# A change to a kernel

A Trainium2 kernel in raw Bass. Each change is traced through the code before it is run; then its result is given, and at the end why.

## The inputs

The reference program's inputs, by name, type and shape:

~~~text
r_dense_features: float32 [2048, 128]
ids: int32 [2048, 26]
tbl_0: float32 [1000, 128]
tbl_1: float32 [1000, 128]
tbl_2: float32 [1000, 128]
tbl_3: float32 [1000, 128]
tbl_4: float32 [1250, 128]
tbl_5: float32 [1250, 128]
tbl_6: float32 [125000, 128]
tbl_7: float32 [1000, 128]
tbl_8: float32 [1000, 128]
tbl_9: float32 [1000, 128]
tbl_10: float32 [1250, 128]
tbl_11: float32 [12500, 128]
tbl_12: float32 [1000, 128]
tbl_13: float32 [1000, 128]
tbl_14: float32 [1250, 128]
tbl_15: float32 [12500, 128]
tbl_16: float32 [1250, 128]
tbl_17: float32 [1000, 128]
tbl_18: float32 [1250, 128]
tbl_19: float32 [1000, 128]
tbl_20: float32 [1250, 128]
tbl_21: float32 [12500, 128]
tbl_22: float32 [1250, 128]
tbl_23: float32 [1000, 128]
tbl_24: float32 [1000, 128]
tbl_25: float32 [12500, 128]
W_top1: float32 [607, 512]
b_top1: float32 [512]
W_top2: float32 [512, 256]
b_top2: float32 [256]
W_top3: float32 [256, 1]
~~~

## The kernel

This version passes the check below.

~~~python
import concourse.bass as bass
from concourse import mybir
from contextlib import ExitStack
P = 128
D = 128
BATCH = 2048
TURNS = 8
SPAN = 2 * P
TABLES = 26
VECTORS = TABLES + 1
LOOKUP_TABLES = [0, 1, 2, 3, 7, 8, 9, 12, 13, 17]
LOOKUPS = len(LOOKUP_TABLES)
BLOCKS = 8
HOTS = 3
COUPLES = -(-LOOKUPS // 2)
BANK_LOADS = [len(range(n, COUPLES, 2)) for n in range(2)]
GATHER_TABLES = [t for t in range(TABLES) if t not in LOOKUP_TABLES]
GATHERS = len(GATHER_TABLES)
SLOT_VECTOR = [0] + [1 + t for t in GATHER_TABLES + LOOKUP_TABLES]
PACK = 4
PACKS = -(-GATHERS // PACK)
QUADS = 4
ROWS = P // QUADS
WIDE = 32
PAIRS, IN_BANK = 16, 8
PLACE_SAMPLE = [64 * (p // 64) + 32 * (p % 2) + p % 64 // 2 for p in range(P)]
HEIGHT = [2, 5, 8, 11, 14, 18, 20, 24, 26]
TRIPLES = len(HEIGHT)
OFFSET = [sum(HEIGHT[:t]) for t in range(TRIPLES)]
assert sum(HEIGHT) == P
COLS = 3
TERMS = COLS + 1
HIDDEN1, HIDDEN2 = 512, 256
CHUNKS1, CHUNKS2 = HIDDEN1 // P, HIDDEN2 // P
STEPS = CHUNKS1 + CHUNKS2 + 1
MID = LOOKUPS - 3
ITEMS = LOOKUPS + TERMS
RAW = 4
SPLIT_ORDER = list(range(RAW, LOOKUPS)) + list(range(RAW)) + list(range(LOOKUPS, ITEMS))
SPLIT_AT = [SPLIT_ORDER.index(n) for n in range(ITEMS)]
def build(nc, dense_t, gather_ids, lookup_ids, gather_tables, lookup_tables, w_terms, b1, w2, b2, w3, out):
    fp32, f32r, i32 = mybir.dt.float32, mybir.dt.float32r, mybir.dt.int32
    ACT = mybir.ActivationFunctionType
    ALU = mybir.AluOpType
    with ExitStack() as ctx:
        def sbuf(name, shape, dtype=fp32, stack=ctx):
            return stack.enter_context(nc.sbuf_tensor(name, shape, dtype))
        def psum(name, shape):
            return ctx.enter_context(nc.psum_tensor(name, shape, fp32))
        def sem(name):
            return ctx.enter_context(nc.semaphore(name))
        w1_high = sbuf("w1_high", [P, TERMS, HIDDEN1], f32r)
        with ExitStack() as early:
            raw_w = sbuf("raw_w", [P, TERMS + 1, HIDDEN1], stack=early)
        w1_low = sbuf("w1_low", [P, TERMS, HIDDEN1], f32r)
        h1 = sbuf("h1", [P, CHUNKS1, SPAN])
        terms_high = sbuf("terms_high", [P, 2, TERMS, P], f32r)
        terms_low = sbuf("terms_low", [P, 2, TERMS, P], f32r)
        h2 = sbuf("h2", [P, CHUNKS2, SPAN])
        gsb = sbuf("gsb", [P, VECTORS, P])
        idx = sbuf("idx", [P, 2 * TURNS, GATHERS], i32)
        ids = [sbuf(f"ids{n}", [P, 2, SPAN], i32) for n in range(2)]
        rows = [sbuf(f"rows{b}", [P, GATHERS, D]) for b in range(2)]
        vecT = sbuf("vecT", [P, SPAN, WIDE])
        terms = sbuf("terms", [P, 2, TERMS, P])
        y = sbuf("y", [1, SPAN])
        w2s = sbuf("w2s", [P, CHUNKS1, HIDDEN2])
        w3s = sbuf("w3s", [P, CHUNKS2])
        b1s = sbuf("b1s", [P, CHUNKS1])
        b2s = sbuf("b2s", [P, CHUNKS2])
        ident = sbuf("ident", [P, P])
        table_high = [sbuf(f"table_high{t}", [P, BLOCKS, D], f32r) for t in range(LOOKUPS)]
        with ExitStack() as early:
            raw_table = [sbuf(f"raw_table{t}", [P, BLOCKS, D], stack=early) for t in range(LOOKUPS)]
        table_low = [sbuf(f"table_low{t}", [P, BLOCKS, D], f32r) for t in range(LOOKUPS)]
        onehot = [sbuf(f"onehot{n}", [P, BLOCKS, SPAN], f32r) for n in range(HOTS)]
        row_number = sbuf("row_number", [P, BLOCKS])
        psI = [psum(f"psI{n}", [P, 2, SPAN]) for n in range(2)]
        psT = psum("psT", [P, 2, 512])
        psG = psum("psG", [P, 2, 512])
        psM = psum("psM", [P, 2, 512])
        idx_in = sem("idx_in")
        ids_in = [sem(f"ids_in{n}") for n in range(2)]
        dense_in = sem("dense_in")
        gathered = [[sem(f"gathered{b}_{k}") for k in range(PACKS)] for b in range(2)]
        constants_in = sem("constants_in")
        rest_zeroed = sem("rest_zeroed")
        item_in = [sem(f"item_in{n}") for n in range(ITEMS)]
        ident_zeroed = sem("ident_zeroed")
        ident_ready = sem("ident_ready")
        row_number_ready = sem("row_number_ready")
        w_dense_ready = sem("w_dense_ready")
        item_high = sem("item_high")
        raw_in_bank = sem("raw_in_bank")
        item_low = sem("item_low")
        ids_spread = [sem(f"ids_spread{n}") for n in range(2)]
        onehot_ready = sem("onehot_ready")
        looked_up = sem("looked_up")
        lookup_moved = sem("lookup_moved")
        dense_moved = sem("dense_moved")
        pack_ready = sem("pack_ready")
        scalar_packs = sem("scalar_packs")
        vector_packs = sem("vector_packs")
        gram_ready = sem("gram_ready")
        scalar_gram = sem("scalar_gram")
        vector_gram = sem("vector_gram")
        spread_in = [sem(f"spread_in{b}") for b in range(2)]
        high_ready = sem("high_ready")
        low_ready = sem("low_ready")
        mlp_ready = sem("mlp_ready")
        mlp_moved = sem("mlp_moved")
        y_stored = sem("y_stored")
        SPREAD = 16 * TRIPLES
        SP_TRIPLES = 5
        block = ctx.enter_context(nc.Block())
        def pack_slots(k):
            return min(PACK, GATHERS - k * PACK)
        V_PACKS = [[], list(range(1, PACKS, 2))]
        S_PACKS = [[k for k in range(PACKS) if k not in V_PACKS[b]] for b in range(2)]
        def pack_moved(turn, b, k):
            if k in V_PACKS[b]:
                each = [len(v) for v in V_PACKS]
                return vector_packs, turn * sum(each) + b * each[0] + V_PACKS[b].index(k) + 1
            each = [len(s) for s in S_PACKS]
            return scalar_packs, turn * sum(each) + b * each[0] + S_PACKS[b].index(k) + 1
        def pack_bank(b, k):
            return psT[:, k % 2, :] if b else psG[:, k % 2, :]
        def gram_banks(r):
            return psG if r else psT
        def item(n):
            if n < LOOKUPS:
                return raw_table[n][:, :, :], table_high[n][:, :, :], table_low[n][:, :, :]
            j = n - LOOKUPS
            return raw_w[:, j, :], w1_high[:, j, :], w1_low[:, j, :]
        def load_table(queue, n):
            queue.dma_start(raw_table[n][:, :, :].rearrange("p k d -> p (k d)"), lookup_tables[n])\
                 .then_inc(item_in[n], 16)
        def spread_triple(queue, b, t):
            flat = "p j s -> p (j s)"
            queue.dma_start(terms[OFFSET[t]:OFFSET[t] + HEIGHT[t], b, 0:COLS, :].rearrange(flat),
                            gsb[ROWS * b:ROWS * b + HEIGHT[t], COLS * t:COLS * (t + 1), :].rearrange(flat))\
                 .then_inc(spread_in[b], 16)
        @block.sync
        def _(sp):
            def load_ids(turn, q, first=False):
                if q >= 2 or not first:
                    sp.wait_ge(ids_spread[q % 2], turn * BANK_LOADS[q % 2] + q // 2)
                n = min(2, LOOKUPS - 2 * q)
                sp.dma_start(ids[q % 2][:, 0:n, :],
                             lookup_ids[turn:turn + 1, 2 * q:2 * q + n, :].to_broadcast([P, n, SPAN]))\
                  .then_inc(ids_in[q % 2], 16)
            def load_dense(turn):
                sp.dma_start(terms[:, :, COLS, :],
                             dense_t[:, turn * SPAN:(turn + 1) * SPAN].rearrange("d (b s) -> d b s", b=2))\
                  .then_inc(dense_in, 16)
            def spread(turn, b, triples=TRIPLES):
                sp.wait_ge(scalar_gram, turn * 4 + 2 * b + 2)
                sp.wait_ge(vector_gram, turn * 4 + 2 * b + 2)
                for t in range(triples):
                    spread_triple(sp, b, t)
            load_ids(0, 0, True)
            sp.dma_start(idx[:, :, :], gather_ids).then_inc(idx_in, 16)
            load_table(sp, 0)
            load_ids(0, 1, True)
            for n in range(2, 6):
                load_table(sp, n)
            load_ids(0, 2)
            load_table(sp, 6)
            load_table(sp, 7)
            load_ids(0, 3)
            load_table(sp, 8)
            load_table(sp, 9)
            load_dense(0)
            for j in range(TERMS):
                sp.dma_start(raw_w[:, j, :], w_terms[:, j, :]).then_inc(item_in[LOOKUPS + j], 16)
            sp.dma_start(raw_w[:, TERMS, :], w_terms[:, TERMS, :]).then_inc(item_in[ITEMS - 1], 16)
            load_ids(0, 4)
            sp.dma_start(w2s[:, :, :], w2.rearrange("(k p) n -> p k n", p=P)).then_inc(constants_in, 16)
            sp.dma_start(w3s[:, :], w3).then_inc(constants_in, 16)
            sp.dma_start(b1s[:, :], b1).then_inc(constants_in, 16)
            sp.dma_start(b2s[:, :], b2).then_inc(constants_in, 16)
            load_ids(1, 1)
            load_ids(1, 0)
            def ids_and_spreads(turn, more):
                if more:
                    load_ids(turn + 1, 0)
                    load_ids(turn + 1, 3)
                    load_ids(turn + 1, 2)
                spread(turn, 0)
                if more:
                    load_ids(turn + 1, 4)
                spread(turn, 1, TRIPLES if more else SP_TRIPLES)
            def one_turn(turn, more):
                if more:
                    load_ids(turn + 1, 1)
                sp.wait_ge(low_ready, turn * 2)
                load_dense(turn)
                ids_and_spreads(turn, more)
            load_ids(1, 3)
            load_ids(1, 2)
            spread(0, 0)
            load_ids(1, 4)
            spread(0, 1)
            for turn in range(1, TURNS):
                one_turn(turn, turn < TURNS - 1)
        @block.gpsimd
        def _(pool):
            pool.memset(ident[:, :], 0.0).then_inc(ident_zeroed, 1)
            pool.iota(row_number[:, :], pattern=[[1, BLOCKS]], base=0, channel_multiplier=BLOCKS,
                      allow_small_or_imprecise_dtypes=True)\
                .then_inc(row_number_ready, 1)
            pool.wait_ge(ident_zeroed, 1)
            pool.affine_select(out=ident[:, :], in_=ident[:, :], compare_op=ALU.not_equal, fill=1.0,
                               base=0, pattern=[[-1, P]], channel_multiplier=1).then_inc(ident_ready, 1)
            def split_weights():
                for n in range(LOOKUPS, ITEMS):
                    raw, high, low = item(n)
                    pool.wait_ge(item_high, SPLIT_AT[n] + 1)
                    pool.wait_ge(item_low, SPLIT_AT[n])
                    pool.tensor_tensor(low, raw, high.bitcast(fp32), ALU.subtract).then_inc(item_low, 1)
            pool.wait_ge(idx_in, 16)
            for turn in range(TURNS):
                if turn == 1:
                    pool.wait_ge(item_in[ITEMS - 1], 2 * 16)
                    pool.tensor_tensor(raw_w[:, COLS, :], raw_w[:, COLS, :], raw_w[:, TERMS, :], ALU.add)\
                        .then_inc(w_dense_ready, 1)
                for b in range(2):
                    for s, table in enumerate(gather_tables):
                        k = s // PACK
                        if (turn, b, s) == (1, 0, 3 * PACK):
                            split_weights()
                        if turn and s % PACK == 0:
                            pool.wait_ge(pack_ready, (turn - 1) * (2 * PACKS) + b * PACKS + k + 1)
                        pool.indirect_dma_start(
                            out=rows[b][:, s, :], out_offset=None, in_=table,
                            in_offset=bass.IndirectOffsetOnAxis(ap=idx[:, 2 * turn + b, s:s + 1], axis=0),
                        ).then_inc(gathered[b][k], 16)
        @block.tensor
        def _(pe):
            def look_up(turn, u, first=False):
                if u >= 2:
                    pe.wait_ge(lookup_moved, turn * LOOKUPS + u - 1)
                elif not first:
                    pe.wait_ge(scalar_gram, turn * 4 - 1)
                    pe.wait_ge(vector_gram, turn * 4 - 1)
                if first and u < RAW:
                    pe.wait_ge(item_in[u], 16)
                elif first:
                    pe.wait_ge(item_low, SPLIT_AT[u] + 1)
                pe.wait_ge(onehot_ready, turn * LOOKUPS + u + 1)
                o = psT[:, u % 2, 0:SPAN]
                for k in range(BLOCKS):
                    hot = onehot[u % HOTS][:, k, :]
                    if first and u < RAW:
                        last = pe.matmul(o, raw_table[u][:, k, :], hot.bitcast(fp32),
                                         start=k == 0, stop=k == BLOCKS - 1)
                        continue
                    pe.matmul(o, table_high[u][:, k, :], hot, start=k == 0, stop=False)
                    last = pe.matmul(o, table_low[u][:, k, :], hot, start=False, stop=k == BLOCKS - 1)
                last.then_inc(looked_up, 1)
            def transpose(turn, b, k, first=False):
                pe.wait_ge(gathered[b][k], (turn + 1) * (16 * pack_slots(k)))
                if k >= 2:
                    pe.wait_ge(*pack_moved(turn, b, k - 2))
                elif b == 1:
                    pe.wait_ge(scalar_gram, turn * 4 + 1)
                    pe.wait_ge(vector_gram, turn * 4 + 1)
                elif not first:
                    pe.wait_ge(scalar_gram, turn * 4)
                    pe.wait_ge(vector_gram, turn * 4)
                for s in range(pack_slots(k)):
                    last = pe.transpose(pack_bank(b, k)[:, s * P:(s + 1) * P], rows[b][:, k * PACK + s, :], ident[:, :])
                last.then_inc(pack_ready, 1)
            def gram_ready_to_go(turn, b):
                for k in range(max(0, PACKS - 3), PACKS):
                    pe.wait_ge(*pack_moved(turn, b, k))
                if b == 0:
                    pe.wait_ge(lookup_moved, turn * LOOKUPS + LOOKUPS)
                    pe.wait_ge(dense_moved, turn + 1)
                else:
                    pe.wait_ge(scalar_gram, turn * 4 + 2)
                    pe.wait_ge(vector_gram, turn * 4 + 2)
            def gram(b):
                for r in range(2):
                    for i in range(PAIRS):
                        h, g = divmod(i, IN_BANK)
                        for t in range(2):
                            at = b * P + 64 * t + 2 * (PAIRS * r + i)
                            last = pe.matmul(gram_banks(r)[64 * t:64 * t + 64, h, g * 2 * VECTORS:(g + 1) * 2 * VECTORS],
                                             vecT[:, at:at + 2, :].rearrange("d s v -> d (s v)"),
                                             vecT[:, at:at + 2, 0:VECTORS], start=True, stop=True)
                    last.then_inc(gram_ready, 1)
            def layer1(m, c):
                if c == 0:
                    pe.wait_ge(high_ready, m * 2 + 2)
                    pe.wait_ge(mlp_moved, m * STEPS)
                    pe.wait_ge(item_low, ITEMS)
                    pe.wait_ge(constants_in, 16 * 4)
                elif c >= 2:
                    pe.wait_ge(mlp_moved, m * STEPS + c - 1)
                w = slice(c * P, (c + 1) * P)
                o = psM[:, c % 2, 0:SPAN]
                for j in range(TERMS):
                    pe.matmul(o, w1_high[:, j, w], terms_high[:, :, j, :], start=j == 0, stop=False)
                    pe.matmul(o, w1_low[:, j, w], terms_high[:, :, j, :], start=False, stop=False)
                if c == 0:
                    pe.wait_ge(low_ready, m * 2 + 2)
                for j in range(TERMS):
                    last = pe.matmul(o, w1_high[:, j, w], terms_low[:, :, j, :], start=False, stop=j == TERMS - 1)
                last.then_inc(mlp_ready, 1)
            def layer2(m, c, chunks):
                pe.wait_ge(mlp_moved, m * STEPS + max(chunks[-1] + 1, CHUNKS1 - 1 + c))
                for k in chunks:
                    last = pe.matmul(psM[:, c % 2, 0:SPAN], w2s[:, k, c * P:(c + 1) * P], h1[:, k, :],
                                     start=k == 0, stop=k == CHUNKS1 - 1)
                if chunks[-1] == CHUNKS1 - 1:
                    last.then_inc(mlp_ready, 1)
            def layer3(m):
                for k in range(CHUNKS2):
                    pe.wait_ge(mlp_moved, m * STEPS + CHUNKS1 + k + 1)
                    last = pe.matmul(psM[0:1, 0, 0:SPAN], w3s[:, k:k + 1], h2[:, k, :],
                                     start=k == 0, stop=k == CHUNKS2 - 1)
                last.then_inc(mlp_ready, 1)
            pe.wait_ge(ident_ready, 1)
            def lookups_and_packs(turn, first=False):
                for u in range(MID):
                    look_up(turn, u, first)
                transpose(turn, 0, 0, first)
                transpose(turn, 0, 1, first)
                look_up(turn, MID, first)
                for k in range(2, PACKS):
                    transpose(turn, 0, k)
                for u in range(MID + 1, LOOKUPS):
                    look_up(turn, u, first)
            pe.wait_ge(rest_zeroed, 1)
            lookups_and_packs(0, True)
            gram_ready_to_go(0, 0)
            gram(0)
            for k in range(PACKS):
                transpose(0, 1, k)
            gram_ready_to_go(0, 1)
            gram(1)
            pe.wait_ge(item_low, LOOKUPS)
            FIRST, SECOND = range(CHUNKS1 // 2), range(CHUNKS1 // 2, CHUNKS1)
            with pe.Fori(1, TURNS) as turn:
                lookups_and_packs(turn)
                layer1(turn - 1, 0)
                gram_ready_to_go(turn, 0)
                gram(0)
                for c in range(1, CHUNKS1):
                    layer1(turn - 1, c)
                transpose(turn, 1, 0)
                transpose(turn, 1, 1)
                layer2(turn - 1, 0, FIRST)
                for k in range(2, PACKS):
                    transpose(turn, 1, k)
                layer2(turn - 1, 0, SECOND)
                layer2(turn - 1, 1, range(CHUNKS1))
                gram_ready_to_go(turn, 1)
                gram(1)
                layer3(turn - 1)
            last_turn = TURNS - 1
            for c in range(CHUNKS1):
                layer1(last_turn, c)
            pe.wait_ge(mlp_moved, last_turn * STEPS + CHUNKS1)
            for c in range(CHUNKS2):
                layer2(last_turn, c, range(CHUNKS1))
            layer3(last_turn)
        def move_gram(move, b, r, q):
            at = ROWS * q + PAIRS * r
            y = q % 2 * VECTORS
            return move(gsb[ROWS * b:ROWS * b + VECTORS, :, at:at + PAIRS].rearrange("f v (h g) -> f v h g", h=2),
                        gram_banks(r)[ROWS * q:ROWS * q + VECTORS, :, 0:IN_BANK * 2 * VECTORS]
                        .rearrange("f h (g w) -> f w h g", w=2 * VECTORS)[:, y:y + VECTORS, :, :])
        def pack_places(b, k):
            n = pack_slots(k)
            return (vecT[:, b * P:(b + 1) * P, 1 + k * PACK:1 + k * PACK + n],
                    pack_bank(b, k)[:, 0:n * P].rearrange("d (s p) -> d p s", s=n))
        @block.vector
        def _(dve):
            def make_onehot(turn, u, first=False):
                n = u // 2 % 2
                dve.wait_ge(ids_spread[n], turn * BANK_LOADS[n] + u // 4 + 1)
                if u >= HOTS:
                    dve.wait_ge(looked_up, turn * LOOKUPS + u - HOTS + 1)
                elif not first:
                    dve.wait_ge(looked_up, turn * LOOKUPS - ((LOOKUPS - 1 - u) % HOTS))
                dve.tensor_tensor(onehot[u % HOTS][:, :, :],
                                  psI[n][:, u % 2, :].unsqueeze(1).to_broadcast([P, BLOCKS, SPAN]),
                                  row_number[:, :].unsqueeze(2).to_broadcast([P, BLOCKS, SPAN]),
                                  ALU.is_equal).then_inc(onehot_ready, 1)
            def pack(turn, b, k):
                dve.wait_ge(pack_ready, turn * (2 * PACKS) + b * PACKS + k + 1)
                dve.tensor_copy(*pack_places(b, k)).then_inc(vector_packs, 1)
            def gram(turn, b, first=False):
                if not first:
                    dve.wait_ge(spread_in[b], turn * SPREAD)
                for r in range(2):
                    dve.wait_ge(gram_ready, turn * 4 + 2 * b + r + 1)
                    for q in (2, 3):
                        last = move_gram(dve.tensor_copy, b, r, q)
                    last.then_inc(vector_gram, 1)
            def low_table(n):
                _, high, low = item(n)
                dve.wait_ge(item_high, SPLIT_AT[n] + 1)
                dve.wait_ge(raw_in_bank, SPLIT_AT[n] + 1)
                dve.tensor_tensor(low.rearrange("p k d -> p (k d)"), psM[:, :, :].rearrange("p m n -> p (m n)"),
                                  high.bitcast(fp32).rearrange("p k d -> p (k d)"), ALU.subtract).then_inc(item_low, 1)
            def low_terms(m, b):
                dve.wait_ge(high_ready, m * 2 + b + 1)
                dve.tensor_tensor(terms_low[:, b, :, :], terms[:, b, :, :], terms_high[:, b, :, :].bitcast(fp32),
                                  ALU.subtract).then_inc(low_ready, 1)
            dve.memset(vecT[:, :, VECTORS:WIDE], 0.0).then_inc(rest_zeroed, 1)
            dve.wait_ge(row_number_ready, 1)
            for u in range(HOTS):
                make_onehot(0, u, True)
            for u in range(HOTS, LOOKUPS):
                if RAW + u - HOTS < LOOKUPS:
                    low_table(RAW + u - HOTS)
                make_onehot(0, u)
            low_table(0)
            low_table(1)
            make_onehot(1, 0)
            gram(0, 0, True)
            pack(0, 1, V_PACKS[1][0])
            low_table(2)
            for k in V_PACKS[1][1:]:
                pack(0, 1, k)
            make_onehot(1, 1)
            gram(0, 1, True)
            low_table(3)
            make_onehot(1, 2)
            def one_turn(turn, more):
                for u in range(HOTS, LOOKUPS - 1):
                    make_onehot(turn, u)
                low_terms(turn - 1, 0)
                low_terms(turn - 1, 1)
                make_onehot(turn, LOOKUPS - 1)
                if more:
                    for u in range(HOTS):
                        make_onehot(turn + 1, u)
                gram(turn, 0)
                for k in V_PACKS[1]:
                    pack(turn, 1, k)
                gram(turn, 1)
            with dve.Fori(1, TURNS - 1) as turn:
                one_turn(turn, True)
            one_turn(TURNS - 1, False)
            low_terms(TURNS - 1, 0)
            low_terms(TURNS - 1, 1)
        @block.scalar
        def _(act):
            def spread_ids(turn, q, first=False):
                if q >= 2:
                    act.wait_ge(onehot_ready, turn * LOOKUPS + 2 * (q - 1))
                elif not first:
                    act.wait_ge(onehot_ready, turn * LOOKUPS - 2 * ((COUPLES - 1 - q) % 2))
                n = min(2, LOOKUPS - 2 * q)
                act.wait_ge(ids_in[q % 2], turn * (16 * BANK_LOADS[q % 2]) + 16 * (q // 2 + 1))
                n = min(2, LOOKUPS - 2 * q)
                act.activation(psI[q % 2][:, 0:n, :], ids[q % 2][:, 0:n, :], ACT.Copy).then_inc(ids_spread[q % 2], 1)
            def high_item(n):
                raw, high, _ = item(n)
                if n == ITEMS - 1:
                    act.wait_ge(w_dense_ready, 1)
                else:
                    act.wait_ge(item_in[n], 16)
                act.activation(high, raw, ACT.Copy).then_inc(item_high, 1)
            def raw_to_bank(n):
                if SPLIT_AT[n]:
                    act.wait_ge(item_low, SPLIT_AT[n])
                else:
                    act.wait_ge(item_in[n], 16)
                act.activation(psM[:, :, :].rearrange("p m n -> p (m n)"), item(n)[0].rearrange("p k d -> p (k d)"),
                               ACT.Copy).then_inc(raw_in_bank, 1)
            def move_lookup(turn, u, first=False):
                act.wait_ge(looked_up, turn * LOOKUPS + u + 1)
                if u == 0 and not first:
                    act.wait_ge(gram_ready, turn * 4)
                act.activation(vecT[:, :, 1 + GATHERS + u], psT[:, u % 2, 0:SPAN], ACT.Copy)\
                   .then_inc(lookup_moved, 1)
            def move_dense(turn):
                act.wait_ge(dense_in, turn * 16 + 16)
                for y in range(2):
                    last = act.activation(
                        vecT[:, :, 0].rearrange("d (b t i y) -> d b t i y", b=2, t=2, y=2)[:, :, :, :, y],
                        terms[:, :, COLS, :].rearrange("d b (t y i) -> d b t y i", t=2, y=2)[:, :, :, y, :], ACT.Copy)
                last.then_inc(dense_moved, 1)
            def pack(turn, b, k):
                act.wait_ge(pack_ready, turn * (2 * PACKS) + b * PACKS + k + 1)
                act.activation(*pack_places(b, k), ACT.Copy).then_inc(scalar_packs, 1)
            def gram(turn, b, first=False):
                if not first:
                    act.wait_ge(spread_in[b], turn * SPREAD)
                for r in range(2):
                    act.wait_ge(gram_ready, turn * 4 + 2 * b + r + 1)
                    for q in (0, 1):
                        last = move_gram(lambda to, of: act.activation(to, of, ACT.Copy), b, r, q)
                    last.then_inc(scalar_gram, 1)
            def high_terms(m, b):
                act.wait_ge(spread_in[b], m * SPREAD + SPREAD)
                act.activation(terms_high[:, b, :, :], terms[:, b, :, :], ACT.Copy).then_inc(high_ready, 1)
            def relu1(m, c):
                act.wait_ge(mlp_ready, m * STEPS + c + 1)
                act.activation(h1[:, c, :], psM[:, c % 2, 0:SPAN], ACT.Relu, bias=b1s[:, c:c + 1])\
                   .then_inc(mlp_moved, 1)
            def relu2(m, c):
                act.wait_ge(mlp_ready, m * STEPS + CHUNKS1 + c + 1)
                act.activation(h2[:, c, :], psM[:, c % 2, 0:SPAN], ACT.Relu, bias=b2s[:, c:c + 1])\
                   .then_inc(mlp_moved, 1)
            def store_y(m):
                act.wait_ge(mlp_ready, m * STEPS + STEPS)
                act.wait_ge(y_stored, m * 16 + 16)
                act.activation(y[:, :], psM[0:1, 0, 0:SPAN], ACT.Copy).then_inc(mlp_moved, 1)
                act.wait_ge(mlp_moved, m * STEPS + STEPS)
                act.dma_start(out[:, bass.ds(m * SPAN, SPAN)], y[:, :]).then_inc(y_stored, 16)
            act.sem_inc(y_stored, 16)
            load_table(act, 1)
            spread_ids(0, 0, True)
            spread_ids(0, 1, True)
            high_item(RAW)
            raw_to_bank(RAW)
            for u in range(MID):
                move_lookup(0, u, True)
                if u % 2 == 0 and u // 2 + 2 < COUPLES:
                    spread_ids(0, u // 2 + 2)
                n = SPLIT_ORDER[1 + u]
                high_item(n)
                if n >= RAW:
                    raw_to_bank(n)
            pack(0, 0, 0)
            pack(0, 0, 1)
            move_lookup(0, MID, True)
            spread_ids(1, 1)
            raw_to_bank(0)
            for k in range(2, PACKS):
                pack(0, 0, k)
            high_item(RAW - 2)
            high_item(RAW - 1)
            for u in range(MID + 1, LOOKUPS):
                move_lookup(0, u, True)
                if u == MID + 1:
                    spread_ids(1, 0)
                    move_dense(0)
            raw_to_bank(1)
            raw_to_bank(2)
            act.wait_ge(constants_in, 16 * 4)
            gram(0, 0, True)
            for k in S_PACKS[1]:
                pack(0, 1, k)
            raw_to_bank(3)
            spread_ids(1, 2)
            gram(0, 1, True)
            for n in range(LOOKUPS, ITEMS):
                high_item(n)
            def one_turn(turn, more):
                for u in range(MID):
                    move_lookup(turn, u)
                    if u % 2 == 0 and 3 <= u // 2 + 2 < COUPLES:
                        spread_ids(turn, u // 2 + 2)
                high_terms(turn - 1, 0)
                high_terms(turn - 1, 1)
                pack(turn, 0, 0)
                pack(turn, 0, 1)
                move_lookup(turn, MID)
                if more:
                    spread_ids(turn + 1, 1)
                for k in range(2, PACKS):
                    pack(turn, 0, k)
                for u in range(MID + 1, LOOKUPS):
                    move_lookup(turn, u)
                    if u == MID + 1:
                        move_dense(turn)
                        if more:
                            spread_ids(turn + 1, 0)
                relu1(turn - 1, 0)
                gram(turn, 0)
                for c in range(1, CHUNKS1):
                    relu1(turn - 1, c)
                for k in S_PACKS[1]:
                    pack(turn, 1, k)
                if more:
                    spread_ids(turn + 1, 2)
                relu2(turn - 1, 0)
                relu2(turn - 1, 1)
                gram(turn, 1)
                store_y(turn - 1)
                if not more:
                    act.wait_ge(vector_gram, turn * 4 + 4)
                    for t in range(SP_TRIPLES, TRIPLES):
                        spread_triple(act, 1, t)
            with act.Fori(1, TURNS - 1) as turn:
                one_turn(turn, True)
            one_turn(TURNS - 1, False)
            last_turn = TURNS - 1
            high_terms(last_turn, 0)
            high_terms(last_turn, 1)
            for c in range(CHUNKS1):
                relu1(last_turn, c)
            for c in range(CHUNKS2):
                relu2(last_turn, c)
            store_y(last_turn)
            act.wait_ge(y_stored, 16 * (TURNS + 1))
def kernel(**inputs):
    import numpy as np
    import concourse.bacc as bacc
    from concourse.bass_utils import run_bass_kernel_spmd
    nc = bacc.Bacc("TRN2", target_bir_lowering=False, num_devices=1, dynamic_dma_scratch_size=8192)
    arrays = {}
    def give(name, a):
        a = np.ascontiguousarray(a)
        arrays[name] = a
        return nc.dram_tensor(name, a.shape, mybir.dt.from_np(a.dtype), kind="ExternalInput").ap()
    w1 = np.asarray(inputs["W_top1"])
    row_of_pair = {}
    for f in range(VECTORS):
        for g in range(f + 1, VECTORS):
            row_of_pair[f, g] = D + len(row_of_pair)
    w_terms = np.zeros((P, TERMS + 1, HIDDEN1), w1.dtype)
    for g in range(VECTORS):
        t, j = divmod(g, COLS)
        for f in range(g):
            u, v = sorted((SLOT_VECTOR[f], SLOT_VECTOR[g]))
            w_terms[OFFSET[t] + f, j] = w1[row_of_pair[u, v]]
    w_terms[:, COLS] = w1[:D]
    w_terms[:, COLS + 1] = w1[D + len(row_of_pair):]
    ids = np.asarray(inputs["ids"]).reshape(2 * TURNS, P, TABLES)[:, PLACE_SAMPLE, :].reshape(BATCH, TABLES)
    def on_partitions(t):
        table = np.asarray(inputs[f"tbl_{t}"])
        padded = np.zeros((P * BLOCKS, D), table.dtype)
        padded[:len(table)] = table
        return padded.reshape(P, BLOCKS * D)
    out = nc.dram_tensor("y_out", (1, BATCH), mybir.dt.float32, kind="ExternalOutput").ap()
    build(nc,
          give("dense_t", np.asarray(inputs["r_dense_features"]).T),
          give("gather_ids", ids[:, GATHER_TABLES].reshape(2 * TURNS, P, GATHERS).transpose(1, 0, 2)),
          give("lookup_ids", ids[:, LOOKUP_TABLES].reshape(TURNS, SPAN, LOOKUPS).transpose(0, 2, 1)),
          [give(f"tbl_{t}", inputs[f"tbl_{t}"]) for t in GATHER_TABLES],
          [give(f"tbl_{t}", on_partitions(t)) for t in LOOKUP_TABLES],
          give("w_terms", w_terms),
          give("b1", np.asarray(inputs["b_top1"]).reshape(CHUNKS1, P).T),
          give("w2", inputs["W_top2"]),
          give("b2", np.asarray(inputs["b_top2"]).reshape(CHUNKS2, P).T),
          give("w3", np.asarray(inputs["W_top3"]).reshape(CHUNKS2, P).T),
          out)
    r = run_bass_kernel_spmd(nc, [arrays], core_ids=[0])
    return r.results[0]["y_out"].reshape(BATCH, 1)
~~~

## The check

Each version is built for the chip and then run in the instruction-level simulator with its race detector on. The run must end, and the outputs must be finite and agree with the reference within bounds. A version can fail by a data race, a semaphore race, a deadlock, NaN or inf, wrong values, a read of memory that it has not written, or a refusal by the build. The simulator fills memory that was never written with NaN and refuses most reads of bytes that still belong to an earlier tile.

## Change 1, to the kernel above

~~~diff
--- before.py
+++ after.py
@@ -33,6 +33,7 @@
 HIDDEN1, HIDDEN2 = 512, 256
 CHUNKS1, CHUNKS2 = HIDDEN1 // P, HIDDEN2 // P
 STEPS = CHUNKS1 + CHUNKS2 + 1
+WARM = 28
 MID = LOOKUPS - 3
 ITEMS = LOOKUPS + TERMS
 RAW = 4
@@ -79,7 +80,9 @@
         psT = psum("psT", [P, 2, 512])
         psG = psum("psG", [P, 2, 512])
         psM = psum("psM", [P, 2, 512])
-        idx_in = sem("idx_in")
+        idx_in = [sem(f"idx_in{n}") for n in range(2)]
+        first_ids_in = sem("first_ids_in")
+        first_ids_spread = sem("first_ids_spread")
         ids_in = [sem(f"ids_in{n}") for n in range(2)]
         dense_in = sem("dense_in")
         gathered = [[sem(f"gathered{b}_{k}") for k in range(PACKS)] for b in range(2)]
@@ -105,13 +108,15 @@
         scalar_gram = sem("scalar_gram")
         vector_gram = sem("vector_gram")
         spread_in = [sem(f"spread_in{b}") for b in range(2)]
+        pool_spread_in = sem("pool_spread_in")
         high_ready = sem("high_ready")
         low_ready = sem("low_ready")
         mlp_ready = sem("mlp_ready")
         mlp_moved = sem("mlp_moved")
         y_stored = sem("y_stored")
         SPREAD = 16 * TRIPLES
-        SP_TRIPLES = 5
+        ACT_TRIPLES, POOL_TRIPLES = [5, 6], [0, 1, 2, 3]
+        SP_TRIPLES = [t for t in range(TRIPLES) if t not in ACT_TRIPLES + POOL_TRIPLES]
         block = ctx.enter_context(nc.Block())
         def pack_slots(k):
             return min(PACK, GATHERS - k * PACK)
@@ -132,14 +137,16 @@
                 return raw_table[n][:, :, :], table_high[n][:, :, :], table_low[n][:, :, :]
             j = n - LOOKUPS
             return raw_w[:, j, :], w1_high[:, j, :], w1_low[:, j, :]
+        def last_bank(c):
+            return psM[:, c // 2, c % 2 * SPAN:(c % 2 + 1) * SPAN]
         def load_table(queue, n):
             queue.dma_start(raw_table[n][:, :, :].rearrange("p k d -> p (k d)"), lookup_tables[n])\
                  .then_inc(item_in[n], 16)
-        def spread_triple(queue, b, t):
+        def spread_triple(queue, b, t, done=None):
             flat = "p j s -> p (j s)"
             queue.dma_start(terms[OFFSET[t]:OFFSET[t] + HEIGHT[t], b, 0:COLS, :].rearrange(flat),
                             gsb[ROWS * b:ROWS * b + HEIGHT[t], COLS * t:COLS * (t + 1), :].rearrange(flat))\
-                 .then_inc(spread_in[b], 16)
+                 .then_inc(spread_in[b] if done is None else done, 16)
         @block.sync
         def _(sp):
             def load_ids(turn, q, first=False):
@@ -153,16 +160,17 @@
                 sp.dma_start(terms[:, :, COLS, :],
                              dense_t[:, turn * SPAN:(turn + 1) * SPAN].rearrange("d (b s) -> d b s", b=2))\
                   .then_inc(dense_in, 16)
-            def spread(turn, b, triples=TRIPLES):
+            def spread(turn, b, triples=range(TRIPLES)):
                 sp.wait_ge(scalar_gram, turn * 4 + 2 * b + 2)
                 sp.wait_ge(vector_gram, turn * 4 + 2 * b + 2)
-                for t in range(triples):
+                for t in triples:
                     spread_triple(sp, b, t)
-            load_ids(0, 0, True)
-            sp.dma_start(idx[:, :, :], gather_ids).then_inc(idx_in, 16)
+            sp.dma_start(idx[:, 0:2, :], gather_ids[:, 0:2, :]).then_inc(idx_in[0], 16)
             load_table(sp, 0)
+            sp.dma_start(ids[0][:, 1, :], lookup_ids[0:1, 1, :].to_broadcast([P, SPAN])).then_inc(ids_in[0], 16)
+            load_table(sp, 1)
             load_ids(0, 1, True)
-            for n in range(2, 6):
+            for n in (4, 2, 5, 3):
                 load_table(sp, n)
             load_ids(0, 2)
             load_table(sp, 6)
@@ -170,11 +178,12 @@
             load_ids(0, 3)
             load_table(sp, 8)
             load_table(sp, 9)
+            load_ids(0, 4)
             load_dense(0)
+            sp.dma_start(idx[:, 2:, :], gather_ids[:, 2:, :]).then_inc(idx_in[1], 16)
             for j in range(TERMS):
                 sp.dma_start(raw_w[:, j, :], w_terms[:, j, :]).then_inc(item_in[LOOKUPS + j], 16)
             sp.dma_start(raw_w[:, TERMS, :], w_terms[:, TERMS, :]).then_inc(item_in[ITEMS - 1], 16)
-            load_ids(0, 4)
             sp.dma_start(w2s[:, :, :], w2.rearrange("(k p) n -> p k n", p=P)).then_inc(constants_in, 16)
             sp.dma_start(w3s[:, :], w3).then_inc(constants_in, 16)
             sp.dma_start(b1s[:, :], b1).then_inc(constants_in, 16)
@@ -189,7 +198,7 @@
                 spread(turn, 0)
                 if more:
                     load_ids(turn + 1, 4)
-                spread(turn, 1, TRIPLES if more else SP_TRIPLES)
+                spread(turn, 1, range(TRIPLES) if more else SP_TRIPLES)
             def one_turn(turn, more):
                 if more:
                     load_ids(turn + 1, 1)
@@ -218,9 +227,10 @@
                     pool.wait_ge(item_high, SPLIT_AT[n] + 1)
                     pool.wait_ge(item_low, SPLIT_AT[n])
                     pool.tensor_tensor(low, raw, high.bitcast(fp32), ALU.subtract).then_inc(item_low, 1)
-            pool.wait_ge(idx_in, 16)
+            pool.wait_ge(idx_in[0], 16)
             for turn in range(TURNS):
                 if turn == 1:
+                    pool.wait_ge(idx_in[1], 16)
                     pool.wait_ge(item_in[ITEMS - 1], 2 * 16)
                     pool.tensor_tensor(raw_w[:, COLS, :], raw_w[:, COLS, :], raw_w[:, TERMS, :], ALU.add)\
                         .then_inc(w_dense_ready, 1)
@@ -235,6 +245,10 @@
                             out=rows[b][:, s, :], out_offset=None, in_=table,
                             in_offset=bass.IndirectOffsetOnAxis(ap=idx[:, 2 * turn + b, s:s + 1], axis=0),
                         ).then_inc(gathered[b][k], 16)
+            pool.wait_ge(scalar_gram, 4 * TURNS)
+            pool.wait_ge(vector_gram, 4 * TURNS)
+            for t in POOL_TRIPLES:
+                spread_triple(pool, 1, t, pool_spread_in)
         @block.tensor
         def _(pe):
             def look_up(turn, u, first=False):
@@ -360,11 +374,41 @@
                 gram(1)
                 layer3(turn - 1)
             last_turn = TURNS - 1
+            pe.wait_ge(high_ready, TURNS * 2)
+            pe.wait_ge(low_ready, TURNS * 2)
+            for c in (2, 3, 1, 0):
+                if c == 0:
+                    pe.wait_ge(mlp_moved, last_turn * STEPS)
+                w = slice(c * P, (c + 1) * P)
+                pe.matmul(last_bank(c), w1_high[:, COLS, w], terms_high[:, :, COLS, :], start=True, stop=False)
+                pe.matmul(last_bank(c), w1_low[:, COLS, w], terms_high[:, :, COLS, :], start=False, stop=False)
+                pe.matmul(last_bank(c), w1_high[:, COLS, w], terms_low[:, :, COLS, :], start=False, stop=False)
+            pe.wait_ge(scalar_gram, TURNS * 4)
+            pe.wait_ge(vector_gram, TURNS * 4)
+            for n in range(WARM):
+                pe.matmul(psT[:, n % 2, 0:SPAN], table_high[0][:, n % BLOCKS, :], onehot[0][:, n % BLOCKS, :],
+                          start=True, stop=True)
+            pe.wait_ge(high_ready, TURNS * 2 + 1)
             for c in range(CHUNKS1):
-                layer1(last_turn, c)
+                w = slice(c * P, (c + 1) * P)
+                for j in range(COLS):
+                    pe.matmul(last_bank(c), w1_high[:, j, w], terms_high[:, :, j, :], start=False, stop=False)
+                    pe.matmul(last_bank(c), w1_low[:, j, w], terms_high[:, :, j, :], start=False, stop=False)
+                if c == 0:
+                    pe.wait_ge(low_ready, TURNS * 2 + 1)
+                for j in range(COLS):
+                    last = pe.matmul(last_bank(c), w1_high[:, j, w], terms_low[:, :, j, :],
+                                     start=False, stop=j == COLS - 1)
+                last.then_inc(mlp_ready, 1)
+            pe.wait_ge(mlp_moved, last_turn * STEPS + CHUNKS1 - 1)
+            for k in range(CHUNKS1 - 1):
+                for c in range(CHUNKS2):
+                    pe.matmul(psM[:, c % 2, 0:SPAN], w2s[:, k, c * P:(c + 1) * P], h1[:, k, :],
+                              start=k == 0, stop=False)
             pe.wait_ge(mlp_moved, last_turn * STEPS + CHUNKS1)
             for c in range(CHUNKS2):
-                layer2(last_turn, c, range(CHUNKS1))
+                pe.matmul(psM[:, c % 2, 0:SPAN], w2s[:, CHUNKS1 - 1, c * P:(c + 1) * P], h1[:, CHUNKS1 - 1, :],
+                          start=False, stop=True).then_inc(mlp_ready, 1)
             layer3(last_turn)
         def move_gram(move, b, r, q):
             at = ROWS * q + PAIRS * r
@@ -380,7 +424,10 @@
         def _(dve):
             def make_onehot(turn, u, first=False):
                 n = u // 2 % 2
-                dve.wait_ge(ids_spread[n], turn * BANK_LOADS[n] + u // 4 + 1)
+                if first and u == 0:
+                    dve.wait_ge(first_ids_spread, 1)
+                else:
+                    dve.wait_ge(ids_spread[n], turn * BANK_LOADS[n] + u // 4 + 1)
                 if u >= HOTS:
                     dve.wait_ge(looked_up, turn * LOOKUPS + u - HOTS + 1)
                 elif not first:
@@ -406,6 +453,9 @@
                 dve.wait_ge(raw_in_bank, SPLIT_AT[n] + 1)
                 dve.tensor_tensor(low.rearrange("p k d -> p (k d)"), psM[:, :, :].rearrange("p m n -> p (m n)"),
                                   high.bitcast(fp32).rearrange("p k d -> p (k d)"), ALU.subtract).then_inc(item_low, 1)
+            def low_last(first, end):
+                dve.tensor_tensor(terms_low[:, 1, first:end, :], terms[:, 1, first:end, :],
+                                  terms_high[:, 1, first:end, :].bitcast(fp32), ALU.subtract).then_inc(low_ready, 1)
             def low_terms(m, b):
                 dve.wait_ge(high_ready, m * 2 + b + 1)
                 dve.tensor_tensor(terms_low[:, b, :, :], terms[:, b, :, :], terms_high[:, b, :, :].bitcast(fp32),
@@ -419,16 +469,15 @@
                     low_table(RAW + u - HOTS)
                 make_onehot(0, u)
             low_table(0)
+            make_onehot(1, 0)
             low_table(1)
-            make_onehot(1, 0)
+            low_table(2)
             gram(0, 0, True)
-            pack(0, 1, V_PACKS[1][0])
-            low_table(2)
-            for k in V_PACKS[1][1:]:
+            low_table(3)
+            for k in V_PACKS[1]:
                 pack(0, 1, k)
             make_onehot(1, 1)
             gram(0, 1, True)
-            low_table(3)
             make_onehot(1, 2)
             def one_turn(turn, more):
                 for u in range(HOTS, LOOKUPS - 1):
@@ -442,12 +491,16 @@
                 gram(turn, 0)
                 for k in V_PACKS[1]:
                     pack(turn, 1, k)
+                if not more:
+                    low_terms(turn, 0)
+                    dve.wait_ge(high_ready, TURNS * 2)
+                    low_last(COLS, TERMS)
                 gram(turn, 1)
             with dve.Fori(1, TURNS - 1) as turn:
                 one_turn(turn, True)
             one_turn(TURNS - 1, False)
-            low_terms(TURNS - 1, 0)
-            low_terms(TURNS - 1, 1)
+            dve.wait_ge(high_ready, TURNS * 2 + 1)
+            low_last(0, COLS)
         @block.scalar
         def _(act):
             def spread_ids(turn, q, first=False):
@@ -500,23 +553,33 @@
             def high_terms(m, b):
                 act.wait_ge(spread_in[b], m * SPREAD + SPREAD)
                 act.activation(terms_high[:, b, :, :], terms[:, b, :, :], ACT.Copy).then_inc(high_ready, 1)
-            def relu1(m, c):
+            def high_last_dense():
+                act.activation(terms_high[:, 1, COLS, :], terms[:, 1, COLS, :], ACT.Copy).then_inc(high_ready, 1)
+            def high_last_pairs():
+                act.wait_ge(spread_in[1], TURNS * SPREAD - 16 * len(POOL_TRIPLES))
+                act.wait_ge(pool_spread_in, 16 * len(POOL_TRIPLES))
+                act.activation(terms_high[:, 1, 0:COLS, :], terms[:, 1, 0:COLS, :], ACT.Copy).then_inc(high_ready, 1)
+            def relu1(m, c, bank=None):
                 act.wait_ge(mlp_ready, m * STEPS + c + 1)
-                act.activation(h1[:, c, :], psM[:, c % 2, 0:SPAN], ACT.Relu, bias=b1s[:, c:c + 1])\
+                act.activation(h1[:, c, :], psM[:, c % 2, 0:SPAN] if bank is None else bank, ACT.Relu, bias=b1s[:, c:c + 1])\
                    .then_inc(mlp_moved, 1)
             def relu2(m, c):
                 act.wait_ge(mlp_ready, m * STEPS + CHUNKS1 + c + 1)
                 act.activation(h2[:, c, :], psM[:, c % 2, 0:SPAN], ACT.Relu, bias=b2s[:, c:c + 1])\
                    .then_inc(mlp_moved, 1)
-            def store_y(m):
+            def move_y(m):
                 act.wait_ge(mlp_ready, m * STEPS + STEPS)
                 act.wait_ge(y_stored, m * 16 + 16)
                 act.activation(y[:, :], psM[0:1, 0, 0:SPAN], ACT.Copy).then_inc(mlp_moved, 1)
+            def store_y(m):
                 act.wait_ge(mlp_moved, m * STEPS + STEPS)
                 act.dma_start(out[:, bass.ds(m * SPAN, SPAN)], y[:, :]).then_inc(y_stored, 16)
             act.sem_inc(y_stored, 16)
-            load_table(act, 1)
-            spread_ids(0, 0, True)
+            act.dma_start(ids[0][:, 0, :], lookup_ids[0:1, 0, :].to_broadcast([P, SPAN])).then_inc(first_ids_in, 16)
+            act.wait_ge(first_ids_in, 16)
+            act.activation(psI[0][:, 0, :], ids[0][:, 0, :], ACT.Copy).then_inc(first_ids_spread, 1)
+            act.wait_ge(ids_in[0], 16)
+            act.activation(psI[0][:, 1, :], ids[0][:, 1, :], ACT.Copy).then_inc(ids_spread[0], 1)
             spread_ids(0, 1, True)
             high_item(RAW)
             raw_to_bank(RAW)
@@ -528,11 +591,11 @@
                 high_item(n)
                 if n >= RAW:
                     raw_to_bank(n)
+            raw_to_bank(0)
             pack(0, 0, 0)
             pack(0, 0, 1)
             move_lookup(0, MID, True)
             spread_ids(1, 1)
-            raw_to_bank(0)
             for k in range(2, PACKS):
                 pack(0, 0, k)
             high_item(RAW - 2)
@@ -546,9 +609,9 @@
             raw_to_bank(2)
             act.wait_ge(constants_in, 16 * 4)
             gram(0, 0, True)
+            raw_to_bank(3)
             for k in S_PACKS[1]:
                 pack(0, 1, k)
-            raw_to_bank(3)
             spread_ids(1, 2)
             gram(0, 1, True)
             for n in range(LOOKUPS, ITEMS):
@@ -583,22 +646,27 @@
                     spread_ids(turn + 1, 2)
                 relu2(turn - 1, 0)
                 relu2(turn - 1, 1)
+                if not more:
+                    high_terms(turn, 0)
+                    high_last_dense()
                 gram(turn, 1)
+                move_y(turn - 1)
+                if not more:
+                    act.wait_ge(scalar_gram, turn * 4 + 4)
+                    act.wait_ge(vector_gram, turn * 4 + 4)
+                    for t in ACT_TRIPLES:
+                        spread_triple(act, 1, t)
                 store_y(turn - 1)
-                if not more:
-                    act.wait_ge(vector_gram, turn * 4 + 4)
-                    for t in range(SP_TRIPLES, TRIPLES):
-                        spread_triple(act, 1, t)
             with act.Fori(1, TURNS - 1) as turn:
                 one_turn(turn, True)
             one_turn(TURNS - 1, False)
             last_turn = TURNS - 1
-            high_terms(last_turn, 0)
-            high_terms(last_turn, 1)
+            high_last_pairs()
             for c in range(CHUNKS1):
-                relu1(last_turn, c)
+                relu1(last_turn, c, last_bank(c))
             for c in range(CHUNKS2):
                 relu2(last_turn, c)
+            move_y(last_turn)
             store_y(last_turn)
             act.wait_ge(y_stored, 16 * (TURNS + 1))
 def kernel(**inputs):
~~~

### Trace

1. Hunks in order.
- `WARM = 28` is new. `idx_in` becomes two semaphores. `first_ids_in`, `first_ids_spread` and `pool_spread_in` are new.
- The triples of the last turn are split over the ACT, Pool and SP queues.
- `last_bank(c)` puts four 256-column chunks into the two banks of psM.
- `spread_triple` takes a `done` semaphore.
- The SP startup loads are reordered, and idx is loaded in two parts.
- Pool waits on `idx_in[1]` at turn 1 and issues four triples at the end.
- The PE tail has early dense matmuls, warm matmuls into psT, pair matmuls, and an interleaved layer 2.
- DVE waits on `first_ids_spread`, reorders its low tables, and splits the last low terms.
- ACT splits the first ids spread, reorders `raw_to_bank`, splits the last high terms, and splits `store_y` into `move_y` and `store_y`.

2. Is idx loaded before each gather? Turn 0 reads `idx[:, 0:2, s]`, which `idx_in[0]` covers. Turn 1 reads columns 2 and 3, covered by `pool.wait_ge(idx_in[1], 16)`. Both halves are waited for in full.

3. Startup ids. ACT loads row 0 on `first_ids_in`, and SP loads row 1 on `ids_in[0]`, which reaches 16. `spread_ids(0, 2)` then wants 16 * (1 + 1) = 32, so the old counts hold. `ids_spread[0]` becomes 1 after row 1 is spread, and `load_ids(0, 2)` waits for 1, behind both in-order ACT reads. `make_onehot(0, 0)` waits for `first_ids_spread` 1, and `make_onehot(0, 1)` for `ids_spread[0]` 1. The bytes are ordered.

4. Is the bank ordered too? psI[0] is [P, 2, 256] fp32, exactly 2 KiB, so one bank. DVE may read columns 0-255 while ACT writes columns 256-511. The Trainium skill's PSUM page says two engines in one bank and quadrant collide even at disjoint columns. No line orders this pair. The hazard stays open. It counts in the check only if the detector works by bank and not by bytes, which the printed lines do not show.

5. Prologue deadlock? SPLIT_ORDER is 4..9, 0, 1, 2, 3, 10..13. ACT's loop over u = 0..6 banks tables 5 to 9, then `raw_to_bank(0)` waits for item_low 6. DVE gives that in `low_table(9)` at u = 8, after `make_onehot(0, 7)`, which needs looked_up 5. No cycle. DVE's `low_table(0)` gives 7, which `raw_to_bank(1)` takes. `make_onehot(1, 0)` needs ids_spread[0] = 4, given by `spread_ids(1, 0)` at u = 8, ahead of `raw_to_bank(1)`. `low_table(1)` gives 8, which `raw_to_bank(2)` takes; `low_table(2)` gives 9, taken by `raw_to_bank(3)` after `gram(0, 0)` on ACT. DVE's `low_table(3)` comes after its own gram and needs nothing from ACT's later packs. This runs through.

6. Tail counts. high_ready is 14 after `high_terms(6, 1)`, 15 after `high_terms(7, 0)`, 16 after the dense part, 17 after the pairs. low_ready goes 14, 15, 16, 17 with `low_terms(7, 0)`, `low_last(COLS, TERMS)` and `low_last(0, COLS)`. The PE waits are 16, 16, 17, 17. ACT reaches 16 before `gram(7, 1)` and needs only SP's `spread(7, 0)`, which waits for gram counts of 30. Both gram semaphores reach 30 in `gram(7, 0)`. No circle.

7. Spread counts. SP_TRIPLES is [4, 7, 8], ACT has [5, 6], Pool has four. spread_in[1] ends at 8 * 144 - 64 = 1088, and ACT waits for exactly that and for 64 on `pool_spread_in`. Both are full totals, so no partial completion satisfies them. ACT waits for `scalar_gram` and `vector_gram` 32 before its DMAs, and Pool does too.

8. Overwrites in terms_high and terms_low. `high_terms(7, 0)` follows `relu2(6, 1)`, whose mlp_ready comes after all layer 1 matmuls of m = 6. `low_terms(7, 0)` waits for 15 in turn. Ordered.

9. y: `move_y(7)` waits for 128. The initial 16 plus seven stores give 128. Good. The warm matmuls write psT after both gram counts reach 32, and read table_high[0] and onehot[0], both long written. That output is never read.

10. PE tail, psM. `last_bank(0)` and `last_bank(1)` are the halves of bank 0; 2 and 3 are the halves of bank 1. Does each open group keep its partial sum? The order is `for c in (2, 3, 1, 0)`, and each c begins with `start=True, stop=False`:
- c = 2 clears bank 1's bits, overwrites columns 0-255, then adds two products. Its bits are set and it holds the dense part.
- c = 3 starts with True in the same bank. By the Trainium skill's PSUM page, the first matmul of a group clears the bits of the whole 2 KiB bank on the quadrants written; here M = 128, so all four. The bits of c = 2 are now clear, and its data remains.
- c = 1 starts bank 0, then c = 0 starts it again and clears the bits of c = 1.

11. The first pair matmul on c = 1 or c = 2 has `start=False`. The bits are clear, so it overwrites. The sum of three dense products in those chunks is lost, and later matmuls accumulate only the pair terms. Chunks 0 and 3 keep their dense part, since nothing starts in their banks afterwards; the warm matmuls touch psT alone. Therefore h1 chunks 1 and 2 of the last turn, half of the 512 hidden units for 256 samples, miss the contribution of `w_terms[:, COLS]`. On a chip the result is finite and clearly off.

12. Bank sharing in the tail. c = 1 is written before `mlp_moved` 49 is awaited, while `move_y(6)` may read bank 0 columns 0-255. Likewise `relu1(7, 0)` may read bank 0 while PE writes c = 1, and layer 2's c = 1 writes bank 1 while `relu1(7, 3)` reads its other half. The bytes are disjoint and unordered by bank, the same class as step 4.

13. Layer 2 tail: the wait for mlp_moved CHUNKS1 - 1 frees chunks 0 to 2. The two groups lie in different banks, so their starts do not hit each other. k = 3 waits for 4. Values there are right given h1.

14. Weighing. The cleared bits in steps 10 and 11 occur on every schedule and on a chip give finite wrong values in the last 256 outputs. The bank sharing of steps 4 and 12 is a chip hazard that a bank-level detector would report earlier. It is the main rival forecast. Semaphore totals and waits close. The forecast is wrong values.

Verdict before the run: it gives wrong values (chance of passing: 22 in 100).

### Result

The version failed with a data race.

~~~text
PsumBankConflict: PSUM bank conflict (core 0): Activation WRITE(psI0) and the earlier DVE READ(psI0) both use PSUM bank 0, partitions 0-31, and nothing orders them: the earlier instruction is DVE instruction #2 and engine Activation is only synchronized with DVE instructions through #0.
Prior Instruction I-2162 : DVE TensorTensor wait:S[first_ids_spread]>=1 out=[dt.float32r@onehot0_set:[[2048, 128], [1, 2048]]] in=[dt.float32@psI0_set:[[512, 128], [0, 8], [1, 256]], dt.float32@row_number_set:[[8, 128], [1, 8], [0, 256]]] op=AluOpType.is_equal  update:S[onehot_ready]++1
Current Instruction I-2428 : ACT Activation wait:S[ids_in0]>=16 out=[dt.float32@psI0_set+256:[[512, 128], [1, 256]]] in=[dt.int32@ids0_set+256:[[512, 128], [1, 256]], 0, 1, 0] func=ActivationFunctionType.Copy  update:S[ids_spread0]++1
~~~

## Trying a fix

Step 4 found this pair: `make_onehot(0, 0)` reads `psI0` while the activation after `ids_in0` writes `psI0+256`, in one bank. That write must wait for `onehot_ready` 1. Steps 10 to 12 show the same sharing plus cleared bits in `last_bank`, so each chunk needs its own bank.

~~~diff
--- before.py
+++ after.py
@@ -139,5 +139,5 @@
             return raw_w[:, j, :], w1_high[:, j, :], w1_low[:, j, :]
         def last_bank(c):
-            return psM[:, c // 2, c % 2 * SPAN:(c % 2 + 1) * SPAN]
+            return psM[:, c, 0:SPAN] if c < 2 else psI[c - 2][:, 0, :]
         def load_table(queue, n):
             queue.dma_start(raw_table[n][:, :, :].rearrange("p k d -> p (k d)"), lookup_tables[n])\
@@ -580,4 +580,5 @@
             act.activation(psI[0][:, 0, :], ids[0][:, 0, :], ACT.Copy).then_inc(first_ids_spread, 1)
             act.wait_ge(ids_in[0], 16)
+            act.wait_ge(onehot_ready, 1)
             act.activation(psI[0][:, 1, :], ids[0][:, 1, :], ACT.Copy).then_inc(ids_spread[0], 1)
             spread_ids(0, 1, True)
~~~

The first one-hot needs only `first_ids_spread` and `row_number_ready`, so the new wait closes no circle. In the tail, `onehot_ready` 80 has freed both psI banks and `mlp_moved` 48 and 49 free psM. Each start then clears only its own chunk's bank, and layer 2 begins after chunks 0 and 1 are read. PSUM stays at eight banks. The remaining risk is another fault in the reordered prologue or in the split final terms; their counts close, so a pass is likelier. Chance of passing: 86 in 100.

The patched version passed the check.

The run confirms that the two edits together pass the check; neither was tested alone, so the lost dense sums are not proven by a run, and the patched version was not run on a chip. The new wait cures the race by ordering the write behind the read. It gives up the overlap of the second row's spread with the first one-hot. The `last_bank` edit keeps the early dense products.

## Why change 1 failed

The rule that decides the case is in the Trainium skill's PSUM page: two engines on one bank and quadrant need ordering, even at disjoint columns. In the passing kernel one activation in `spread_ids(0, 0, True)` wrote both rows before `ids_spread[0]` rose.

Results on a chip can be wrong too: by that page, overlap raises `PSUM_COLLISION` and colliding reads mostly return wrong data, though a write colliding only with a read landed intact.

The trace in hindsight. Step 4 found the exact pair, then left it open: it counts "only if the detector works by bank and not by bytes, which the printed lines do not show". The printed check names a data race but not whether it is judged by bank; the message shows that it is. Step 14 then ranked tail values above it, although this pair lies in the first instructions and a race stops the run before outputs are compared.

Steps 10 and 11 recount correctly: `start=True` for c = 3 clears the bits of c = 2, and c = 0 clears those of c = 1, so their dense sums are lost. This second fault is real by the code and the PSUM page, but no run showed it. The bank sharings in step 12 also stand by the code, again shown by no run. The patched version has none of them: its `last_bank` gives each chunk a bank of its own, two in psM and two in psI. The other counts hold.

To carry over. When one PSUM write is split so that a reader can start on the first part, check that the second write goes to another bank or another quadrant, or waits for that reader; disjoint columns of one bank and quadrant do not separate two engines.
